# A change to a kernel

A Trainium2 kernel in raw Bass. Each change is traced through the code before it is run; then its result is given, and at the end why.

## The inputs

From the reference program:

~~~python
kernel_name = 'mk_lm_tower_d2_tok_ids768_r4_0ce7c9'
~~~

The reference program's inputs, by name, type and shape:

~~~text
x: int32 [4, 1024]
L0_tok_weight: float32 [192, 50257]
L0_attn_W_qkv: float32 [12, 16, 48]
L0_attn_b_qkv: float32 [12, 48]
L0_attn_W_out: float32 [192, 192]
L0_attn_b_out: float32 [192]
L0_ffn_router_w: float32 [192, 8]
L0_ffn_router_b: float32 [8]
L0_ffn_w1: float32 [8, 192, 512]
L0_ffn_w2: float32 [8, 192, 512]
L0_ffn_w3: float32 [8, 512, 192]
L1_attn_w_qkv: float32 [576, 192]
L1_attn_b_qkv: float32 [576]
L1_attn_w_proj: float32 [192, 192]
L1_attn_b_proj: float32 [192]
L1_attn_projection: float32 [64, 16]
L1_ffn_w_router: float32 [8, 192]
L1_ffn_expert_bias: float32 [8]
L1_ffn_Wg: float32 [8, 384, 192]
L1_ffn_Wu: float32 [8, 384, 192]
L1_ffn_Wd: float32 [8, 192, 384]
L1_ffn_sg: float32 [384, 192]
L1_ffn_su: float32 [384, 192]
L1_ffn_sd: float32 [192, 384]
~~~

## The kernel

This version passes the check below. Parts that the changes do not touch are left out, as marked.

~~~python
from contextlib import ExitStack, contextmanager
import numpy as np
import concourse.bass as bass
from concourse import mybir
F32 = mybir.dt.float32
BF16 = mybir.dt.bfloat16
I32 = mybir.dt.int32
U32 = mybir.dt.uint32
ALU = mybir.AluOpType
ACT = mybir.ActivationFunctionType
AX = mybir.AxisListType
P = 128
D = 192
DB = D - P
B, S = 4, 1024
T = B * S
NT = T // P
CT = 4
CHUNK = CT * P
TB = S // P
H, HD = 12, 16
GH = 4
NG = H // GH
GD = GH * HD
E = 8
EPS = 1e-5
SCALE0 = float(D) ** -0.5
PARTS = 3
Q_STACK = (0, 0, 1, 1, 0, 2)
K_STACK = (0, 1, 0, 1, 2, 0)
SK = len(Q_STACK) * HD
# ... lines 32 to 36 left out
START = 1
@contextmanager
def semaphores(nc):
    taken = []
    def new_sem(name, start=START):
        taken.append(nc.alloc_semaphore(name))
        if start:
            nc.sync.sem_inc(taken[-1], start)
        return taken[-1]
    yield new_sem
# ... lines 47 to 55 left out
def sems(new_sem, names):
    return {n: new_sem(n) for n in names.split()}
# ... lines 58 to 60 left out
        last = nc.vector.bn_stats(stats[:, j, :], tile)
# ... lines 62 to 64 left out
        last = nc.vector.bn_aggr(mv[:, j, :], stats[:, j, :])
# ... lines 66 to 74 left out
        last = nc.vector.tensor_scalar(normed[:, j, :], tile, mv[:, j, 0:1], tmp[:, j:j + 1],
                                       ALU.subtract, ALU.mult)
# ... lines 77 to 85 left out
def load_stacks(eng, s, b, g):
    for which, (stack, order) in enumerate(((s.q_stack, Q_STACK), (s.k_stack, K_STACK))):
        for k, part in enumerate(order):
            src = s.qk_parts[which, part, bass.ds(b * D + g * GD, GD), :]
            eng.dma_start(stack[k * HD:(k + 1) * HD, g, :, :],
                          src.rearrange("(s r) t -> r s t", r=HD)).then_inc(s.loaded[g], 16)
def embed_and_project(nc, a, s):
    with ExitStack() as ctx:
        new_sem = ctx.enter_context(semaphores(nc))
        def sb(name, shape, dt=F32):
            return ctx.enter_context(nc.sbuf_tensor("ep_" + name, shape, dt))
        h, v_nat, ps = s.h, s.v_nat, s.psum
# ... lines 98 to 114 left out
        m = sems(new_sem, "ep_ids ep_weights ep_ones ep_ident ep_qk_ps ep_v_left ep_link ep_pool_link ep_rest")
        two = {n: [new_sem(f"ep_{n}{u}") for u in range(2)] for n in
               ("var", "std", "xn", "xt_ps", "xt", "v_ps", "high", "middle", "low", "sent")}
        gathered = [new_sem(f"ep_gathered{t}", start=0) for t in range(TB)]
# ... lines 119 to 122 left out
        def _(pool):
# ... lines 124 to 129 left out
            for chunk in range(-GATHERED_AHEAD, NT // CT):
                for t in range((chunk + GATHERED_AHEAD) * CT, min((chunk + GATHERED_AHEAD + 1) * CT, NT)):
                    if t >= TB:
                        pool.wait_ge(gathered[t % TB], 16 * (t // TB))
                    pool.indirect_dma_start(out=h[:, t, :], out_offset=None, in_=a["table"],
                                            in_offset=bass.IndirectOffsetOnAxis(ap=ids[:, t:t + 1], axis=0)
                                            ).then_inc(gathered[t % TB], 16)
# ... lines 137 to 160 left out
        def _(dve):
            nc.vector.memset(xt_b[DB:DB + 1, :, :], 1.0).then_inc(m["ep_ones"], 1)
            def tiles_of(u, k):
                return [h[:, k * TB + (u * CT + j), :] for j in range(CT)]
# ... lines 165 to 175 left out
            def split(u, k, r):
# ... lines 177 to 186 left out
            def step(this, prev, nxt):
# ... lines 188 to 191 left out
                split(u, k, 0)
                if nxt:
                    normalise(*nxt, link)
                for half in range(2):
                    dve.wait_ge(two["v_ps"][u], START + 2 * k + half + 1)
                    nc.vector.tensor_copy(v_nat[:, bass.ds(k * TB + u * CT + 2 * half, 2), :],
                                          ps[:, PS_V + half, 0:2 * D].rearrange("p (t d) -> p t d", d=D)
                                          ).then_inc(m["ep_v_left"], 1)
                split(u, k, 1)
                split(u, k, 2)
# ... lines 202 to 207 left out
                act.wait_ge(two["var"][u], START + k + 1)
                nc.scalar.activation(std[:, u], var_eps[:, u], ACT.Sqrt).then_inc(two["std"][u], 1)
            def copy_xt(u, k):
                act.wait_ge(two["xt_ps"][u], START + k + 1)
                act.wait_ge(two["v_ps"][u], START + 2 * k)
                nc.scalar.copy(xt_a[:, u, :], ps[:, PS_XA, :]).then_inc(two["xt"][u], 1)
                nc.scalar.copy(xt_b[0:DB, u, :], ps[0:DB, PS_XB, :]).then_inc(two["xt"][u], 1)
            def start():
                root(0, 0)
                copy_xt(0, 0)
            def step(this, prev, nxt):
                u, k = this
                for r in range(3):
                    act.wait_ge(m["ep_qk_ps"], START + 3 * (2 * k + u) + r + 1)
                    act.wait_ge(two["middle"][u], START + 3 * k)
                    act.wait_ge(two["sent"][u], START + 64 * k)
                    nc.scalar.activation(full[:, u, r, :], ps[:, PS_QK + r, :], ACT.Identity, bias=bias[:, r:r + 1])
                    nc.scalar.activation(parts[:, u, r, 0, :], ps[:, PS_QK + r, :], ACT.Identity,
                                         bias=bias[:, r:r + 1]).then_inc(two["high"][u], 1)
                    if nxt and r == 0:
                        root(*nxt)
                if nxt:
                    copy_xt(*nxt)
            def finish():
                for u in range(2):
                    act.wait_ge(two["sent"][u], START + 64)
                load_stacks(act, s, 0, 0)
            pipeline(act, B, start, step, finish)
        @block.tensor
        def _(pe):
            pe.wait_ge(m["ep_ident"], START + 1)
            pe.wait_ge(m["ep_weights"], START + 80)
            pe.wait_ge(m["ep_ones"], START + 1)
            def transpose(u, k, prev):
                pe.wait_ge(two["xn"][u], START + k + 1)
                if prev:
                    pe.wait_ge(two["xt"][prev[0]], START + 2 * (prev[1] + 1))
                for j in range(CT):
                    nc.tensor.transpose(ps[:, PS_XA, j * P:(j + 1) * P], xn[:, u, j, 0:P], s.ident[:])
                    last = nc.tensor.transpose(ps[0:DB, PS_XB, j * P:(j + 1) * P], xn[:, u, j, P:D], s.ident[:])
                last.then_inc(two["xt_ps"][u], 1)
            def step(this, prev, nxt):
                u, k = this
                pe.wait_ge(two["xt"][u], START + 2 * (k + 1))
                for r in range(3):
                    if prev:
                        pe.wait_ge(two["high"][prev[0]], START + 3 * prev[1] + r + 1)
                    if r < 2:
                        last = nc.tensor.matmul(ps[:, PS_QK + r, :], w_a[:, r, :], xt_a[:, u, :], start=True, stop=True)
                    else:
                        last = nc.tensor.matmul(ps[:, PS_QK + r, :], w_b[:], xt_b[0:DB, u, :], start=True, stop=True)
                    last.then_inc(m["ep_qk_ps"], 1)
                for half in range(2):
                    pe.wait_ge(m["ep_v_left"], START + 2 * (2 * k + u))
                    for j in range(2):
                        toks = slice((2 * half + j) * P, (2 * half + j + 1) * P)
                        dst = ps[:, PS_V + half, j * D:(j + 1) * D]
                        nc.tensor.matmul(dst, xt_a[:, u, toks], wv_a[:], start=True, stop=False)
                        last = nc.tensor.matmul(dst, xt_b[:, u, toks], wv_b[:], start=False, stop=True)
                    last.then_inc(two["v_ps"][u], 1)
                if nxt:
                    transpose(*nxt, this)
            pipeline(pe, B, lambda: transpose(0, 0, None), step, lambda: None)
def softmax_attention(nc, s):
    with ExitStack() as ctx:
        new_sem = ctx.enter_context(semaphores(nc))
        def sb(name, shape, dt=F32):
# ... lines 275 to 298 stand in the diff
        zeros = sb("zeros", [P, D])
        zeroed, zeros_stored = (new_sem("sa_" + n) for n in ("zeroed", "zeros_stored"))
        inv_done, v_init, ones_row = (new_sem("sa_" + n)
                                      for n in ("inv_done", "v_init", "ones_row"))
        LOADS = 2 * len(Q_STACK)
# ... lines 304 to 311 stand in the diff
        def step_units(g, st, last):
            n1, n2 = g + 1, g + 2
            split, tail = [], []
            if st < STEPS - AHEAD:
                if not (last and n1 >= NG):
                    split = max_units(n1 % NG, (AHEAD + st) * PER, (AHEAD + st + 1) * PER)
            elif not (last and n2 >= NG):
                k = st - (STEPS - AHEAD)
                split = max_units(n2 % NG, k * PER, (k + 1) * PER)
            if st == 1 and g > 0:
                tail.append(("out", g - 1, 1))
            if st == TB + 1:
                tail.append(("out", g, 0))
            if st == STEPS - AHEAD + 1 and not (last and n1 >= NG):
                tail += [("rows", n1 % NG, 0), ("rows", n1 % NG, 1)]
            if st == STEPS - 1 and g == NG - 1:
                tail.append(("out", g, 1))
            return split, tail
        def order(last):
            return [u for g in range(NG) for st in range(STEPS) for part in step_units(g, st, last) for u in part]
        RING0 = len(before)
        RING = len(order(False))
        assert RING % SLOTS == 0
        place = {last: {u: n for n, u in enumerate(order(last))} for last in (False, True)}
        def turns(eng, body):
            with eng.Fori(0, B - 1) as b:
                body(b, False)
# ... lines 339 to 349 stand in the diff
                load_stacks(sp, s, 0, g)
            for n in (UNITS, UNITS + 1):
                sp.wait_ge(ring_free[n % SLOTS], START + n // SLOTS + 1)
            load_max(sp, 0, 0)
            sp.wait_ge(zeroed, START + 1)
            for x_rows, n in zip(s.x_rows, (blocks_of(1), blocks_of(2))):
                sp.dma_start(x_rows[0:n * P, :].rearrange("(n p) d -> p n d", p=P),
                             zeros[:].unsqueeze(1).to_broadcast([P, n, D])).then_inc(zeros_stored, 16)
            def sequence(b, last):
                for g in range(NG):
                    if not (last and g == NG - 1):
                        n1, b1 = ((g + 1) % NG, b + (g + 1) // NG)
                        for half in range(2):
                            r, k = uses(b, place[last][("rows", n1, half)])
                            sp.wait_ge(ring_free[r], START + k + 1)
# ... lines 365 to 371 stand in the diff
        @block.gpsimd
        def _(pool):
            nc.gpsimd.memset(v_ext[:], 0.0).then_inc(v_init, 1)
            pool.wait_ge(v_init, START + 1)
            nc.gpsimd.memset(v_ext[:, :, :, :, HD:HD + 1], 1.0).then_inc(v_init, 1)
            pool.wait_ge(v_init, START + 2)
            nc.gpsimd.memset(kst[SK:SK + 1, :, :, :], 1.0).then_inc(ones_row, 1)
            pool.wait_ge(ones_row, START + 1)
            with pool.Fori(0, B) as b:
                for g in range(NG):
                    pool.wait_ge(pv_done[g], START + STEPS * b)
                    src = v_nat[:, bass.ds(b * TB, TB), g * GD:(g + 1) * GD]
                    nc.gpsimd.tensor_copy(v_ext[:, g, :, :, 0:HD], src.rearrange("p t (s d) -> p t s d", s=GH)
                                          ).then_inc(v_ready[g], 1)
        @block.vector
# ... lines 387 to 397 stand in the diff
                                            ALU.mult).then_inc(ring_free[r], 1)
                else:
                    half = unit[2]
                    heads = slot.rearrange("p (i s w) -> p i s w", s=GH, w=W)
                    nc.vector.reciprocal(inv[:, half], heads[:, :, :, HD]).then_inc(inv_done, 1)
                    dve.wait_ge(inv_done, START + b * 2 * NG + 2 * g + half + 1)
                    dst = attn[:, bass.ds(b * TB + half * IT, IT), g * GD:(g + 1) * GD]
                    nc.vector.tensor_tensor(dst.rearrange("p i (s d) -> p i s d", s=GH), heads[:, :, :, 0:HD],
                                            inv[:, half].unsqueeze(3).to_broadcast([P, IT, GH, HD]),
                                            ALU.mult).then_inc(ring_free[r], 1)
            def combine(g, turn, n):
# ... lines 409 to 415 stand in the diff
                if unit[0] == "rows" and unit[2] == 0:
                    combine(unit[1], lambda i: (i % SLOTS, i // SLOTS), n - 1)
                consume(0, n, unit, n % SLOTS, n // SLOTS)
            def sequence(b, last):
                units = order(last)
                newest = {unit[1]: max(i for i, u in enumerate(units[:n]) if u[:2] == ("max", unit[1]))
                          for n, unit in enumerate(units) if unit[0] == "rows"}
                combine_at = {g: min(last_max + SLOTS, place[last][("rows", g, 0)]) for g, last_max in newest.items()}
                for n, unit in enumerate(units):
                    r, k = uses(b, n)
                    for g, last_max in newest.items():
                        if n == combine_at[g]:
                            combine(g, lambda i: uses(b, i), last_max)
                    if unit[0] == "rows":
                        dve.wait_ge(max_stored[unit[1]], START + 16 * (b + 1 if unit[1] == 0 else b))
                    consume(b, n, unit, r, k)
            turns(dve, sequence)
# ... lines 433 to 449 stand in the diff
                if k_half >= 2:
                    r, k = uses(b, place[last][("out", g - 1, half)])
                else:
                    r, k = uses(b - 1, place[False][("out", NG - 1, half)])
                act.wait_ge(ring_full[r], START + k + 1)
                nc.scalar.copy(out_t[:, half, :], ps[:, OUT, :]).then_inc(out_copied[half], 1)
            def sequence(b, last):
                for g in range(NG):
                    for st in range(STEPS):
                        exps(b, g, st)
                        if st == 0 and g > 0:
                            copy_out(b, g - 1, 1, last)
                        if st == TB:
                            copy_out(b, g, 0, last)
                copy_out(b, NG - 1, 1, last)
# ... lines 465 to 497 stand in the diff
                half, kt = st // TB, st % TB
                if st == 0:
# ... lines 500 to 506 stand in the diff
                last.then_inc(pv_done[g], 1)
            for n, unit in enumerate(before):
                if unit[0] == "max" and unit[2:] == (0, 0, 0):
                    pe.wait_ge(loaded[unit[1]], START + 16 * LOADS)
                if unit[0] == "rows":
# ... lines 512 to 533 stand in the diff
                                unit = left.pop(0)
                                ug = unit[1]
                                if unit[2:] == (0, 0, 0):
                                    pe.wait_ge(loaded[ug], START + 16 * LOADS * ((b if ug > g else b + 1) + 1))
                                produce(b, unit, *uses(b, n))
                                n += 1
                        for unit in tail:
                            if unit[0] == "rows":
                                pe.wait_ge(max_done[unit[1]], START + (b + 1 if unit[1] == 0 else b) + 1)
                            produce(b, unit, *uses(b, n))
                            n += 1
            turns(pe, sequence)
def close_attention(nc, a, s, layer):
    with ExitStack() as ctx:
        new_sem = ctx.enter_context(semaphores(nc))
        def sb(name, shape, dt=F32):
            return ctx.enter_context(nc.sbuf_tensor(f"ca{layer}_" + name, shape, dt))
        h, attn, ps = s.h, s.attn, s.psum
        router = a[f"w{layer}_router"]
        RB = router.shape[0] - P
        wo_a = sb("wo_a", [P, D])
        wo_b = sb("wo_b", [DB + 1, D])
        wr_a = sb("wr_a", [P, E])
        wr_b = sb("wr_b", [RB, E])
        rows = sb("rows", [P, 2, CT, D])
        rows_ta = sb("rows_ta", [P, 2, CHUNK])
        rows_tb = sb("rows_tb", [DB + 1, 2, CHUNK])
        x2 = sb("x2", [P, 2, CT, D])
        x2_ta = sb("x2_ta", [P, 2, CHUNK])
        x2_tb = sb("x2_tb", [DB + 1, 2, CHUNK])
        stats = sb("stats", [P, 2, CT, 6])
        mv = sb("mv", [P, 2, CT, 2])
        var_eps = sb("var_eps", [P, 2, CT])
        std = sb("std", [P, 2, CT])
        tmp = sb("tmp", [P, 2, CT])
        weights, ones, chain = (new_sem(f"ca{layer}_{n}") for n in ("weights", "ones", "chain"))
        two = {n: [new_sem(f"ca{layer}_{n}{u}") for u in range(2)] for n in
               ("rows", "rows_ps", "rows_act", "out_ps", "var", "std", "x2", "x2_ps", "x2_act", "x2_dve",
                "logits_ps", "logits", "kept", "added")}
        nc.all_engine_barrier()
        block = ctx.enter_context(nc.Block())
        PS_A, PS_B, PS_O, PS_XA, PS_XB, PS_L = 0, 1, 2, 4, 5, 6
        @block.sync
        def _(sp):
            for dst, src in ((wo_a[:], a[f"w{layer}_out"][0:P, :]), (wo_b[:], a[f"w{layer}_out"][P:D + 1, :]),
                             (wr_a[:], router[0:P, :]), (wr_b[:], router[P:, :])):
                sp.dma_start(dst, src).then_inc(weights, 16)
            for dst, src in s.expert_weights:
                sp.dma_start(dst, src).then_inc(s.experts_loaded, 16)
        def before(sem, u, k):
            return (sem[1], START + k) if u == 0 else (sem[0], START + k + 1)
        def tiles_of(chunk, first=0, n=CT):
            u, k = chunk
            return bass.ds(k * TB + (u * CT + first), n)
        @block.gpsimd
        def _(pool):
            def take(u, k):
                pool.wait_ge(two["rows_ps"][u], START + k)
                pool.nop(nofuse=True)
                nc.gpsimd.tensor_copy(rows[:, u], attn[:, tiles_of((u, k)), :]).then_inc(two["rows"][u], 1)
                pool.wait_ge(two["rows"][u], START + k + 1)
            def keep(u, k):
                pool.wait_ge(two["x2"][u], START + k + 1)
                pool.nop(nofuse=True)
                nc.gpsimd.tensor_copy(attn[:, tiles_of((u, k)), :], x2[:, u]).then_inc(two["kept"][u], 1)
            def step(this, prev, nxt):
                if nxt:
                    take(*nxt)
# ... lines 602 to 605 left out
        def _(dve):
# ... lines 607 to 617 left out
            def step(this, prev, nxt):
# ... lines 619 to 628 left out
                tiles = [h[:, k * TB + (u * CT + j), :] for j in range(CT)]
# ... lines 630 to 718 left out
def route(nc, a, s, layer, k_top):
    with ExitStack() as ctx:
        new_sem = ctx.enter_context(semaphores(nc))
        def sb(name, shape, dt=F32):
            return ctx.enter_context(nc.sbuf_tensor(f"ro{layer}_" + name, shape, dt))
        NBLK, KT = blocks_of(k_top), k_top * NT
        BEFORE = LEAD * layer
        ps = s.psum
# ... lines 727 to 737 left out
        scores = sb("scores", [P, NT, E])
# ... lines 739 to 755 left out
        m = {n: new_sem(f"ro{layer}_{n}") for n in
# ... lines 757 to 779 left out
        def _(act):
            act.wait_ge(m["shifted"], START + 1)
            nc.scalar.activation(exps[:], shifted[:], ACT.Exp).then_inc(m["exps"], 1)
        @block.vector
        def _(dve):
# ... lines 785 to 788 left out
            link(nc.vector.tensor_reduce(top[:], s.logits[:], AX.X, ALU.max))
# ... lines 790 to 792 left out
            link(nc.vector.tensor_reduce(total[:], exps[:], AX.X, ALU.add))
            link(nc.vector.reciprocal(total[:], total[:]))
            link(nc.vector.tensor_tensor(scores[:], exps[:], over(total[:].unsqueeze(2), te), ALU.mult))
            ranked = scores
            if layer == 1:
                dve.wait_ge(m["bias"], START + 16)
                link(nc.vector.tensor_tensor(choice[:], scores[:], over(bias[:].unsqueeze(1), te), ALU.add))
# ... lines 800 to 815 left out
            else:
                for k in range(k_top):
                    dve.wait_ge(m["chosen"], START + k + 1)
                    link(nc.vector.tensor_tensor(picked[:], scores[:], chosen[:, k], ALU.mult))
                    link(nc.vector.tensor_reduce(s.gate[:, k, :], picked[:], AX.X, ALU.add))
# ... lines 821 to 845 left out
            link(nc.vector.tensor_reduce(place_f[:], place[:], AX.X, ALU.add))
# ... lines 847 to 853 left out
            link(nc.vector.tensor_reduce(routed, reached[:], AX.X, ALU.add))
            link(nc.vector.tensor_scalar(routed, routed, float(E - 1), None, ALU.min))
            link(nc.vector.tensor_copy(s.owner[:, 0:NBLK + 2 * BEFORE], owner[:]))
def experts(nc, a, s, layer, k_top, x_rows, y_rows, out):
    with ExitStack() as ctx:
        new_sem = ctx.enter_context(semaphores(nc))
        def sb(name, shape, dt=F32):
            return ctx.enter_context(nc.sbuf_tensor(f"ex{layer}_" + name, shape, dt))
# ... lines 862 to 869 left out
        PAIRS = LAST + FIRST
        ps = s.psum
# ... lines 872 to 879 left out
        (loaded, x_ps, xt_done, half_done, gate_ps, silu_done, up_ps, g_done, g_ps, g_t_done, y_ps, y_done, stored,
         w_b_done, rows_placed) = (new_sem(f"ex{layer}_{n}") for n in (
             "loaded", "x_ps", "xt", "half", "gate_ps", "silu", "up_ps", "g", "g_ps", "g_t", "y_ps", "y", "stored",
             "w_b", "rows_placed"))
        scattered = [new_sem(f"ex{layer}_scattered{i}", start=0) for i in range(8)]
        if layer == 1:
            PAIR, BUFS = 2, 4
            ROUNDS = NT // (BUFS * PAIR)
            rows = sb("rows", [P, BUFS, k_top, PAIR, D])
            landed = [[new_sem(f"ex_landed{p}_{i}", start=0) for i in range(k_top * PAIR)] for p in range(BUFS)]
            weighted, out_stored = (new_sem("ex_" + n) for n in ("weighted", "out_stored"))
            summed = [new_sem(f"ex_summed{p}") for p in range(BUFS)]
# ... lines 892 to 931 left out
        def _(sp):
# ... lines 933 to 949 left out
            if layer == 1:
                for i in range(0, NT // PAIR, 2):
                    for p in (i % BUFS, (i + 1) % BUFS):
                        sp.wait_ge(summed[p], START + k_top * (i // BUFS + 1))
                    first, n = i * PAIR, 2 * PAIR
                    sp.dma_start(out[first * P:(first + n) * P, :].rearrange("(t p) d -> p t d", p=P),
                                 s.h[:, first:first + n, :]).then_inc(out_stored, 16)
# ... lines 957 to 978 left out
        def _(dve):
# ... lines 980 to 1004 left out
            def mix(n):
# ... lines 1006 to 1008 left out
                pair = slice(n * PAIR, (n + 1) * PAIR)
                for k in range(k_top):
                    weight = s.gate[:, k, pair].unsqueeze(2).to_broadcast([P, PAIR, D])
                    nc.vector.tensor_tensor(rows[:, p, k], rows[:, p, k], weight, ALU.mult).then_inc(weighted, 1)
                for k in range(k_top):
                    dve.wait_ge(weighted, START + k_top * n + k + 1)
                    dve.wait_ge(summed[p], START + k_top * c + k)
                    nc.vector.tensor_tensor(s.h[:, pair, :], s.h[:, pair, :], rows[:, p, k], ALU.add
# ... lines 1017 to 1121 left out
def relu_attention(nc, a, s, y_rows):
    with ExitStack() as ctx:
        new_sem = ctx.enter_context(semaphores(nc))
        def sb(name, shape, dt=F32):
            return ctx.enter_context(nc.sbuf_tensor("ra_" + name, shape, dt))
        h, attn, ps = s.h, s.attn, s.psum
        V1 = HD + 1
        HH = H // 2
        PAIRS = H // 2
        PA = P // (2 * HD)
        FA = 2 * PA * M_FEAT
        FB = H * M_FEAT - FA
        NORM = float(HD) ** -0.25
        CTX, SLOTS = 4, 3
        PS_XA, PS_XB = 6, 3
        OUT = (7, 6)
# ... lines 1138 to 1161 left out
        landed = [[new_sem(f"ra_landed{u}_{j}", start=0) for j in range(CT)] for u in range(2)]
        mixed = [new_sem(f"ra_mixed{u}") for u in range(2)]
        weights, ones, halved, chain, inv_done = (new_sem("ra_" + n) for n in
                                                  ("weights", "ones", "halved", "chain", "inv_done"))
        ring_full, ring_act, ring_dve = ([new_sem(f"ra_{n}{i}") for i in range(SLOTS)]
                                         for n in ("ring_full", "ring_act", "ring_dve"))
        var, ln_std, normed, xt_full, xt = ([new_sem(f"ra_{n}{u}") for u in range(2)] for n in
                                            ("var", "std", "normed", "xt_full", "xt"))
        context_full, context_ready, accumulated = (new_sem("ra_" + n) for n in
                                                    ("context_full", "context_ready", "accumulated"))
        out_full = [new_sem(f"ra_out_full{i}") for i in range(2)]
        out_free = [new_sem(f"ra_out_free{i}") for i in range(2)]
        nc.all_engine_barrier()
        block = ctx.enter_context(nc.Block())
        UNITS = ([("qk", r, "act") for r in range(3)] + [("v", i, "act") for i in range(CT)] + [("qf", p, "dve") for p in range(PAIRS)]
                 + [("kf", i, "dve") for i in range(2 * CT)])
        assert 2 * len(UNITS) % SLOTS == 0
        PER_BODY = 2 * len(UNITS) // SLOTS
        def readers(eng, n_last):
            return [sum(1 for n in range(n_last) if n % SLOTS == i and UNITS[n % len(UNITS)][2] == eng)
                    for i in range(SLOTS)]
        TOTAL = {eng: readers(eng, 2 * len(UNITS)) for eng in ("act", "dve")}
        ring_free = {"act": ring_act, "dve": ring_dve}
        def at(kind, i, u):
            return u * len(UNITS) + [x[:2] for x in UNITS].index((kind, i))
        def full(b, n):
            return ring_full[n % SLOTS], START + PER_BODY * b + n // SLOTS + 1
        def left(b, n):
            eng = UNITS[n % len(UNITS)][2]
            return ring_free[eng][n % SLOTS], START + TOTAL[eng][n % SLOTS] * b + readers(eng, n + 1)[n % SLOTS]
        def wait_left(eng, b, numbers):
            newest = {(UNITS[n % len(UNITS)][2], n % SLOTS): n for n in sorted(numbers)}
            for n in newest.values():
                eng.wait_ge(*left(b, n))
# ... lines 1196 to 1202 left out
        def _(pool):
            nc.gpsimd.memset(context[:], 0.0).then_inc(ones, 1)
            pool.wait_ge(ones, START + 1)
            nc.gpsimd.memset(v_ext[:, :, :, :, HD:V1], 1.0).then_inc(ones, 1)
            for t in range(NT):
                u, k = t // CT % 2, t // TB
# ... lines 1209 to 1214 left out
        def _(dve):
# ... lines 1216 to 1219 left out
            def features(b, n, dst):
                dve.wait_ge(*full(b, n))
                nc.vector.tensor_scalar(dst, ps[:, n % SLOTS, 0:dst.shape[-1]], 0.0, KERNEL_EPS, ALU.max, ALU.add
                                        ).then_inc(ring_dve[n % SLOTS], 1)
            def tiles_of(u, k):
                return [h[:, k * TB + (u * CT + j), :] for j in range(CT)]
            def close_experts(u, k, link):
                for j in range(CT):
                    dve.wait_ge(landed[u][j], 16 * (k + 1))
                chunk = bass.ds(k * TB + u * CT, CT)
# ... lines 1230 to 1245 left out
            def step(this, prev, nxt):
# ... lines 1247 to 1249 left out
                for i in range(2):
                    dve.wait_ge(out_full[i], START + TB // 2 * k)
                for p in range(PAIRS):
                    features(k, at("qf", p, u), q_feat[:, p, u * CHUNK:(u + 1) * CHUNK])
                for j in range(CT):
                    dve.wait_ge(accumulated, START + TB * k + max(u * CT + j - 1, 0))
                    features(k, at("kf", 2 * j, u), k_feat[:, j % 2, 0:FA])
                    features(k, at("kf", 2 * j + 1, u), k_feat[:, j % 2, FA:])
# ... lines 1258 to 1260 left out
            def copy_contexts(k):
                dve.wait_ge(accumulated, START + TB * (k + 1))
# ... lines 1263 to 1271 left out
            def divide(k):
                for t in range(TB):
                    i = t % 2
                    dve.wait_ge(out_full[i], START + TB // 2 * k + t // 2 + 1)
                    heads = ps[:, OUT[i], 0:H * V1].rearrange("p (h v) -> p h v", v=V1)
                    nc.vector.reciprocal(inv[:, i, :], heads[:, :, HD]).then_inc(inv_done, 1)
                    dve.wait_ge(inv_done, START + TB * k + t + 1)
                    nc.vector.tensor_tensor(attn[:, k * TB + t, :].rearrange("p (h d) -> p h d", d=HD),
                                            heads[:, :, 0:HD], inv[:, i, :].unsqueeze(2).to_broadcast([P, H, HD]),
# ... lines 1281 to 1283 left out
        def _(act):
# ... lines 1285 to 1293 left out
            def step(this, prev, nxt):
                u, k = this
                for n, (kind, i, eng) in enumerate(UNITS):
                    if eng != "act":
                        continue
                    n += u * len(UNITS)
                    slot = n % SLOTS
                    act.wait_ge(*full(k, n))
                    if kind == "qk":
                        ins = nc.scalar.activation(qk[:, u, i, :], ps[:, slot, :], ACT.Identity,
                                                   bias=half_bias[:, i:i + 1], scale=NORM)
                    else:
                        ins = nc.scalar.copy(v_ext[:, u, i, :, 0:HD],
                                             ps[:, slot, 0:D].rearrange("p (h d) -> p h d", d=HD))
                    ins.then_inc(ring_act[slot], 1)
# ... lines 1309 to 1317 left out
        def _(pe):
            pe.wait_ge(weights, START + 112)
            pe.wait_ge(halved, START + 2)
            def slot_left(b, n):
                slot = n % SLOTS
                for eng in ("act", "dve"):
                    count = readers(eng, n)[slot]
                    if n >= SLOTS:
                        if UNITS[(n - SLOTS) % len(UNITS)][2] == eng:
                            pe.wait_ge(ring_free[eng][slot], START + TOTAL[eng][slot] * b + count)
                    else:
                        pe.wait_ge(ring_free[eng][slot], START + TOTAL[eng][slot] * b)
            def unit(b, u, kind, i):
                n = at(kind, i, u)
                slot = n % SLOTS
                slot_left(b, n)
                if kind == "qk":
                    nc.tensor.matmul(ps[:, slot, :], w_a[:, i, :], xt_a[:, u, :], start=True, stop=False)
                    last = nc.tensor.matmul(ps[:, slot, :], w_b[:, i, :], xt_b[0:DB, u, :], start=False, stop=True)
                elif kind == "v":
                    toks = slice(i * P, (i + 1) * P)
                    nc.tensor.matmul(ps[:, slot, 0:D], xt_a[:, u, toks], wv_a[:], start=True, stop=False)
                    last = nc.tensor.matmul(ps[:, slot, 0:D], xt_b[:, u, toks], wv_b[:], start=False, stop=True)
                elif kind == "qf":
                    if i < PA:
                        last = nc.tensor.matmul(ps[:, slot, :], feat_a[:, i * P:(i + 1) * P], qk[:, u, 0, :],
                                                start=True, stop=True)
                    else:
                        last = nc.tensor.matmul(ps[:, slot, :], feat_b[:, 0, (i - PA) * P:(i - PA + 1) * P],
                                                qk[:, u, 2, :], start=True, stop=True)
                else:
                    toks = slice(i // 2 * P, (i // 2 + 1) * P)
                    if i % 2 == 0:
                        last = nc.tensor.matmul(ps[:, slot, 0:FA], qk[:, u, 1, toks], feat_a[:], start=True, stop=True)
                    else:
                        last = nc.tensor.matmul(ps[:, slot, 0:FB], qk[:, u, 2, toks], feat_b[:, 1, :],
                                                start=True, stop=True)
                last.then_inc(ring_full[slot], 1)
            def accumulate(b, u, j):
                t = u * CT + j
                needed = [at("kf", 2 * j, u), at("kf", 2 * j + 1, u)]
                if j == 0:
                    needed += [at("v", i, u) for i in range(CT)]
# ... lines 1361 to 1363 left out
                for p in range(PAIRS):
                    bank, col = p // (PAIRS // 2), p % (PAIRS // 2) * HH * V1
                    heads = slice(bank * HH, (bank + 1) * HH)
                    last = nc.tensor.matmul(ps[:, CTX + bank, col:col + HH * V1], k_feat[:, j % 2, p * P:(p + 1) * P],
                                            v_ext[:, u, j, heads, :].rearrange("p h v -> p (h v)"),
                                            start=(t == 0 and col == 0), stop=(t == TB - 1), skip_group_check=True)
                last.then_inc(accumulated, 1)
            def transpose(u, k, this):
                pe.wait_ge(normed[u], START + k + 1)
                if this:
                    pe.wait_ge(xt[this[0]], START + 2 * (this[1] + 1))
                    pe.wait_ge(out_free[1], START + TB // 2 * this[1])
                for j in range(CT):
                    nc.tensor.transpose(ps[:, PS_XA, j * P:(j + 1) * P], xn[:, u, j, 0:P], s.ident[:])
                    last = nc.tensor.transpose(ps[0:DB, PS_XB, j * P:(j + 1) * P], xn[:, u, j, P:D], s.ident[:])
                last.then_inc(xt_full[u], 1)
            def outputs(k, nxt):
                pe.wait_ge(context_ready, START + k + 1)
                wait_left(pe, k, [at("qf", p, u) for p in range(PAIRS) for u in range(2)])
                for t in range(TB):
                    i = t % 2
                    pe.wait_ge(out_free[i], START + TB // 2 * k + t // 2)
                    if t == 1 and nxt:
                        pe.wait_ge(xt[nxt[0]], START + 2 * (nxt[1] + 1))
                    for p in range(PAIRS):
                        bank = p // (PAIRS // 2)
                        last = nc.tensor.matmul(ps[:, OUT[i], bank * HH * V1:(bank + 1) * HH * V1],
# ... lines 1391 to 1393 left out
            def step(this, prev, nxt):
# ... lines 1395 to 1400 left out
                wait_left(pe, k, [at("qk", i, u) for i in range(3)])
# ... lines 1402 to 1405 left out
                for j in range(CT):
# ... lines 1407 to 1409 left out
                    elif u == 0:
                        transpose(*nxt, this)
                    accumulate(k, u, j)
                if u == 1:
                    if nxt:
                        transpose(*nxt, this)
                    outputs(k, nxt)
# ... lines 1417 to 1420 left out
def expert_weights(nc, a, layer):
    up_a, up_b, down = (a[f"e{layer}_{n}"] for n in ("up_a", "up_b", "down"))
    with ExitStack() as ctx:
        new_sem = ctx.enter_context(semaphores(nc))
        def sb(name, shape):
            return ctx.enter_context(nc.sbuf_tensor(f"w_e{layer}_{name}", shape, F32))
        tiles = sb("up_a", up_a.shape), sb("up_b", [P] + list(up_b.shape[2:])), sb("down", down.shape)
        full, half = tiles[0], tiles[1]
        loads = [(full[:, 0], up_a[:, 0]), (full[0:DB, 1], up_a[DB:P, 1]), (full[DB:P, 1], up_b[:, 1]),
                 (half[DB:P], up_b[:, 0]), (half[0:DB], up_a[0:DB, 1]), (tiles[2][:], down)]
        yield tiles, loads, new_sem(f"experts{layer}_loaded")
def tower(nc, a, out):
    with ExitStack() as ctx:
        def sb(name, shape, dt=F32):
            return ctx.enter_context(nc.sbuf_tensor(name, shape, dt))
# ... lines 1436 to 1449 left out
        with (semaphores(nc) as new_sem, nc.sbuf_tensor("v_nat", [P, NT, D], F32) as s.v_nat,
              nc.sbuf_tensor("q_stack", [SK + 1, NG, GH, S], BF16) as s.q_stack,
              nc.sbuf_tensor("k_stack", [SK + 1, NG, GH, S], BF16) as s.k_stack):
            s.loaded = [new_sem(f"stacks_loaded{g}") for g in range(NG)]
# ... lines 1454 to 1463 left out
def _layouts(x, L0_tok_weight, L0_attn_W_qkv, L0_attn_b_qkv, L0_attn_W_out, L0_attn_b_out, L0_ffn_router_w,
# ... lines 1465 to 1473 left out
    for hd in range(H):
        at = slice(hd * HD, (hd + 1) * HD)
        for k in range(3):
            blocks[k, at, at] = L0_attn_W_qkv[hd, :, k * HD:(k + 1) * HD]
    bq, bk, bv = (np.asarray(L0_attn_b_qkv)[:, k * HD:(k + 1) * HD].reshape(D) for k in range(3))
    q1, k1, v1 = (np.asarray(L1_attn_w_qkv)[k * D:(k + 1) * D].T for k in range(3))
    bq1, bk1, bv1 = (np.asarray(L1_attn_b_qkv)[k * D:(k + 1) * D] for k in range(3))
    feat = np.zeros((H, HD, H, M_FEAT), f)
    for hd in range(H):
        feat[hd, :, hd, :] = np.asarray(L1_attn_projection).T
    feat = feat.reshape(D, H * M_FEAT)
    feat_b = np.zeros((2, P, (H - P // HD) * M_FEAT), f)
    feat_b[0, :DB] = feat[P:, P // HD * M_FEAT:]
    feat_b[1, DB:] = feat[P:, P // HD * M_FEAT:]
# ... lines 1488 to 1492 left out
    return {
# ... lines 1494 to 1507 left out
        "feat_a": np.ascontiguousarray(feat[:P, :P // HD * M_FEAT]),
# ... lines 1509 to 1527 left out
~~~

## The check

Each version is built for the chip and then run in the instruction-level simulator with its race detector on. The run must end, and the outputs must be finite and agree with the reference within bounds. A version can fail by a data race, a semaphore race, a deadlock, NaN or inf, wrong values, a read of memory that it has not written, or a refusal by the build. The simulator fills memory that was never written with NaN and refuses most reads of bytes that still belong to an earlier tile.

## Change 1, to the kernel above

~~~diff
--- before.py
+++ after.py
@@ -275,24 +275,28 @@
             return ctx.enter_context(nc.sbuf_tensor("sa_" + name, shape, dt))
         ps, v_nat, attn = s.psum, s.v_nat, s.attn
         HALF = 512
-        SLOTS = 3
-        OUT = 4 + SLOTS
+        SCORES = 3
+        SLOTS, WIDE = 2, 2
+        RING_AT = SCORES
+        OUT = RING_AT + SLOTS * WIDE
         STEPS = 2 * TB
+        HEADS_BATCH = NG * GH * STEPS
         W = 32
         IT = HALF // P
         qst, kst, loaded = s.q_stack, s.k_stack, s.loaded
         v_ext = sb("v_ext", [P, NG, TB, GH, W])
         probs = sb("probs", [P, 2, GH, HALF])
         out_t = sb("out_t", [P, 2, HALF])
-        half_max = sb("half_max", [P, NG, GH, TB, 2])
-        row_max = sb("row_max", [P, NG, GH, TB])
+        half_max = sb("half_max", [P, NG, 2, TB, GH])
+        row_max = sb("row_max", [P, NG, TB, GH])
         max_rows = sb("max_rows", [HD, NG, 2, P], BF16)
         inv = sb("inv", [P, 2, IT, GH])
         max_dram = nc.dram_tensor("max_rows_dram", [NG, GH * TB, P], BF16, kind="Internal").ap()
         def per_group(name):
             return [new_sem(f"sa_{name}{g}") for g in range(NG)]
         max_stored, max_loaded, v_ready = map(per_group, ("max_stored", "max_loaded", "v_ready"))
-        scores_done, exp_done, pv_done, max_done = map(per_group, ("scores_done", "exp_done", "pv_done", "max_done"))
+        pv_done, max_done = map(per_group, ("pv_done", "max_done"))
+        scores_done, exp_done = (new_sem("sa_" + n) for n in ("scores_done", "exp_done"))
         ring_full = [new_sem(f"sa_ring_full{r}") for r in range(SLOTS)]
         ring_free = [new_sem(f"sa_ring_free{r}") for r in range(SLOTS)]
         out_copied = [new_sem(f"sa_out_copied{r}") for r in range(2)]
@@ -304,8 +308,8 @@
         nc.all_engine_barrier()
         block = ctx.enter_context(nc.Block())
         def max_units(g, first, last):
-            return [("max", g, k // (2 * TB), k // 2 % TB, k % 2) for k in range(first, last)]
-        UNITS = GH * TB * 2
+            return [("max", g, WIDE * (k // (2 * TB)), k // 2 % TB, k % 2) for k in range(first, last)]
+        UNITS = GH // WIDE * TB * 2
         AHEAD = 5
         PER = UNITS // STEPS
         before = max_units(0, 0, UNITS) + [("rows", 0, 0), ("rows", 0, 1)] + max_units(1, 0, AHEAD * PER)
@@ -339,11 +343,14 @@
             body(B - 1, True)
         def uses(b, n):
             return (RING0 + n) % SLOTS, RING // SLOTS * b + (RING0 + n) // SLOTS
+        def score_bank(g, st, hd):
+            return (GH * (STEPS * g + st) + hd) % SCORES
+        assert GH * STEPS * NG % SCORES == 0
         def load_max(sp, g, b):
             sp.dma_start(max_dram[g].rearrange("(u k) t -> k u t", u=2), max_rows[:, g, :, :]).then_inc(max_stored[g], 16)
             sp.wait_ge(max_stored[g], START + 16 * (b + 1))
-            sp.dma_start(qst[SK:SK + 1, g, :, :].rearrange("o s t -> o (s t)"),
-                         max_dram[g].rearrange("(o k) t -> o (k t)", o=1)).then_inc(max_loaded[g], 16)
+            sp.dma_start(qst[SK:SK + 1, g, :, :].rearrange("o s (q t) -> o s q t", t=P),
+                         max_dram[g].rearrange("(o q s) t -> o s q t", o=1, s=GH)).then_inc(max_loaded[g], 16)
         @block.sync
         def _(sp):
             for g in range(1, NG):
@@ -365,7 +372,7 @@
                             sp.nop(nofuse=True)
                         load_max(sp, n1, b1)
                     if not last:
-                        sp.wait_ge(scores_done[g], START + 2 * STEPS * (b + 1))
+                        sp.wait_ge(scores_done, START + HEADS_BATCH * b + GH * STEPS * (g + 1))
                         load_stacks(sp, s, b + 1, g)
             turns(sp, sequence)
             sp.wait_ge(zeros_stored, START + 32)
@@ -387,11 +394,12 @@
         def _(dve):
             def consume(b, n, unit, r, k):
                 kind, g = unit[0], unit[1]
-                slot = ps[:, 4 + r, :]
+                at = RING_AT + WIDE * r
+                slot = ps[:, at, :]
                 dve.wait_ge(ring_full[r], START + k + 1)
                 if kind == "max":
                     hd, qt, half = unit[2:]
-                    nc.vector.tensor_reduce(half_max[:, g, hd, qt, half:half + 1], slot, AX.X,
+                    nc.vector.tensor_reduce(half_max[:, g, half, qt, hd:hd + WIDE], ps[:, at:at + WIDE, :], AX.X,
                                             ALU.max).then_inc(ring_free[r], 1)
                 elif kind == "rows":
                     nc.vector.tensor_scalar(max_rows[:, g, unit[2], :], slot[0:HD, 0:P], -1.0, None,
@@ -409,7 +417,7 @@
                 for i in range(n - SLOTS + 1, n + 1):
                     r, k = turn(i)
                     dve.wait_ge(ring_free[r], START + k + 1)
-                nc.vector.tensor_tensor(row_max[:, g], half_max[:, g, :, :, 0], half_max[:, g, :, :, 1],
+                nc.vector.tensor_tensor(row_max[:, g], half_max[:, g, 0], half_max[:, g, 1],
                                         ALU.max).then_inc(max_done[g], 1)
             nc.vector.memset(zeros[:], 0.0).then_inc(zeroed, 1)
             for n, unit in enumerate(before):
@@ -433,17 +441,17 @@
         @block.scalar
         def _(act):
             def exps(b, g, st):
-                for pair in range(2):
-                    act.wait_ge(scores_done[g], START + 2 * STEPS * b + 2 * st + pair + 1)
-                    if pair == 0:
+                for hd in range(GH):
+                    act.wait_ge(scores_done, START + HEADS_BATCH * b + GH * (STEPS * g + st) + hd + 1)
+                    if hd == 0:
                         if st >= 2:
                             act.wait_ge(pv_done[g], START + STEPS * b + st - 1)
                         elif g > 0:
                             act.wait_ge(pv_done[g - 1], START + STEPS * b + STEPS - 1 + st)
                         else:
                             act.wait_ge(pv_done[NG - 1], START + STEPS * b)
-                    nc.scalar.activation(probs[:, st % 2, 2 * pair:2 * pair + 2, :], ps[:, 2 * pair:2 * pair + 2, :],
-                                         ACT.Exp, scale=SCALE0).then_inc(exp_done[g], 1)
+                    nc.scalar.activation(probs[:, st % 2, hd, :], ps[:, score_bank(g, st, hd), :],
+                                         ACT.Exp, scale=SCALE0).then_inc(exp_done, 1)
             def copy_out(b, g, half, last):
                 act.wait_ge(pv_done[g], START + STEPS * b + TB * (half + 1))
                 k_half = 2 * g + half
@@ -465,33 +473,36 @@
             turns(act, sequence)
         @block.tensor
         def _(pe):
-            def scores(b, g, st, pair, follows):
+            def scores(b, n, first):
+                st, hd = n // GH, n % GH
+                g, st = st // STEPS, st % STEPS
                 half, kt = st // TB, st % TB
-                if pair == 0 and st == 0:
+                if hd == 0 and st == 0:
                     pe.wait_ge(loaded[g], START + 16 * LOADS * (b + 1))
                     pe.wait_ge(max_loaded[g], START + 16 * (b + 1))
-                if follows is not None:
-                    pe.wait_ge(exp_done[follows[0]], START + follows[1] + pair + 1)
-                for hd in (2 * pair, 2 * pair + 1):
-                    last = nc.tensor.matmul(ps[:, hd, :], kst[:, g, hd, kt * P:(kt + 1) * P],
-                                            qst[:, g, hd, half * HALF:(half + 1) * HALF], start=True, stop=True)
-                last.then_inc(scores_done[g], 1)
+                if n >= SCORES or not first:
+                    pe.wait_ge(exp_done, START + HEADS_BATCH * b + n - SCORES + 1)
+                nc.tensor.matmul(ps[:, score_bank(g, st, hd), :], kst[:, g, hd, kt * P:(kt + 1) * P],
+                                 qst[:, g, hd, half * HALF:(half + 1) * HALF], start=True, stop=True
+                                 ).then_inc(scores_done, 1)
             def produce(b, unit, r, k):
                 kind, g = unit[0], unit[1]
                 pe.wait_ge(ring_free[r], START + k)
+                at = RING_AT + WIDE * r
                 if kind == "max":
                     hd, qt, half = unit[2:]
-                    last = nc.tensor.matmul(ps[:, 4 + r, :], qst[0:SK, g, hd, qt * P:(qt + 1) * P],
-                                            kst[0:SK, g, hd, half * 512:(half + 1) * 512], start=True, stop=True)
+                    for i in range(WIDE):
+                        last = nc.tensor.matmul(ps[:, at + i, :], qst[0:SK, g, hd + i, qt * P:(qt + 1) * P],
+                                                kst[0:SK, g, hd + i, half * 512:(half + 1) * 512], start=True, stop=True)
                 elif kind == "rows":
-                    heads = row_max[:, g].rearrange("p s t -> p (s t)")
-                    last = nc.tensor.transpose(ps[0:HD, 4 + r, 0:P], heads[:, unit[2] * HD:(unit[2] + 1) * HD],
+                    heads = row_max[:, g].rearrange("p t s -> p (t s)")
+                    last = nc.tensor.transpose(ps[0:HD, at, 0:P], heads[:, unit[2] * HD:(unit[2] + 1) * HD],
                                                s.ident[:])
                 else:
                     half = unit[2]
                     pe.wait_ge(out_copied[half], START + NG * b + g + 1)
                     for i in range(IT):
-                        last = nc.tensor.transpose(ps[:, 4 + r, i * P:(i + 1) * P],
+                        last = nc.tensor.transpose(ps[:, at, i * P:(i + 1) * P],
                                                    out_t[:, half, i * P:(i + 1) * P], s.ident[:])
                 last.then_inc(ring_full[r], 1)
             def times_v(b, g, st):
@@ -500,7 +511,7 @@
                     pe.wait_ge(v_ready[g], START + b + 1)
                 if kt == 0:
                     pe.wait_ge(out_copied[1 - half], START + NG * b + g + half)
-                pe.wait_ge(exp_done[g], START + 2 * STEPS * b + 2 * st + 2)
+                pe.wait_ge(exp_done, START + HEADS_BATCH * b + GH * (STEPS * g + st + 1))
                 for hd in range(GH):
                     last = nc.tensor.matmul(ps[hd * W:(hd + 1) * W, OUT, :], v_ext[:, g, kt, hd, :],
                                             probs[:, st % 2, hd, :], start=(kt == 0), stop=(kt == TB - 1))
@@ -512,22 +523,24 @@
                     pe.wait_ge(max_done[unit[1]], START + 1)
                 produce(0, unit, n % SLOTS, n // SLOTS)
             pe.wait_ge(ones_row, START + 1)
-            for pair in range(2):
-                scores(0, 0, 0, pair, None)
-            ORDER = ("scores", "maxima", "scores", "maxima", "maxima", "outputs", "maxima")
+            SCORES_AHEAD = GH + 2
+            for n in range(SCORES_AHEAD):
+                scores(0, n, True)
+            ORDER = ("score", "score", "outputs", "score", "maxima", "score", "maxima")
+            LAST_ORDER = ("score", "outputs", "score", "score", "maxima", "score", "maxima")
             def sequence(b, last):
                 n = 0
                 for g in range(NG):
                     for st in range(STEPS):
                         split, tail = step_units(g, st, last)
-                        final = last and g == NG - 1 and st == STEPS - 1
-                        nb, ng, nst = (b, g, st + 1) if st + 1 < STEPS else (b + (g + 1) // NG, (g + 1) % NG, 0)
-                        pair, left = 0, list(split)
-                        for what in ORDER:
-                            if what == "scores":
-                                if not final:
-                                    scores(nb, ng, nst, pair, (g, 2 * STEPS * b + 2 * st))
-                                pair += 1
+                        ahead, left = GH * (STEPS * g + st) + SCORES_AHEAD, list(split)
+                        for what in LAST_ORDER if g == NG - 1 and st == STEPS - 1 else ORDER:
+                            if what == "score":
+                                if ahead < HEADS_BATCH:
+                                    scores(b, ahead, False)
+                                elif not last:
+                                    scores(b + 1, ahead - HEADS_BATCH, False)
+                                ahead += 1
                             elif what == "outputs":
                                 times_v(b, g, st)
                             elif left:
~~~

### Trace

1. The hunks in order.
 - Constants: score banks 0-2, ring slots of two banks at 3-4 and 5-6, OUT=3+4=7. `half_max` becomes [P,NG,2,TB,GH] and `row_max` [P,NG,TB,GH]. `scores_done` and `exp_done` become single semaphores.
 - `max_units` yields head pairs, UNITS=32.
 - `score_bank` is new, and the `qst` max-row DMA is re-indexed.
 - SP waits on the cumulative `scores_done`.
 - DVE reduces two banks at once, and `combine` uses the new axes.
 - ACT does one exp per head.
 - PE gets scores by running number, WIDE matmuls per max unit, a new transpose view and a new `times_v` wait.
 - The PE loop runs six scores ahead, with ORDER and LAST_ORDER.

2. Bank map: 3 score banks + 2*2 ring banks + OUT fill banks 0-7 exactly. Each matmul output is 512 fp32, one bank. Do any two roles share a bank? Ring ends at 6, OUT is 7, so no. `half_max` and `row_max` keep their element counts, so SBUF does not grow.

3. Ring counts. `before` has 32+2+5*2=44 units, so RING0=44. Per group, steps 0-10 give 22 units of n1 and steps 11-15 give 10 of n2, PER being 2. With 6 rows and 6 outs, RING=96+12=108. `RING % SLOTS`=0, so `uses` gives slot (44+n)%2 and turn 54b+(44+n)//2, continuing 22 per slot from `before`. In copy_out, `uses(b - 1, ...)` at b=0 for the last unit n=107 gives -54+75=21, so it asks for START+22, which the 44 early units reach. The negative turn closes.

4. Max units. k=0 gives (0,0,0); k=16 gives (2,0,0); k=31 gives (2,7,1). PE writes `ps[:, at + i, :]` for heads hd and hd+1 and only the second matmul increments `ring_full`. Could DVE read the first bank early? The Trainium skill's TensorE page states that matmuls complete in program order, so the increment covers both. DVE reduces `ps[:, at:at + WIDE, :]`, [P,2,512], along X into `half_max[:, g, half, qt, hd:hd + WIDE]`, [P,2]. All 2*8*4 entries are written before use.

5. `combine`. It waits on `ring_free` for units n-1 and n, one per slot; each slot semaphore is monotone, so every earlier reduction has landed. In `before`, n-1=31 waits on 30 and 31. In the loop `combine_at` is at most last_max+2, both waited units having been issued. In the last batch at g=1 no n2 units follow, so rows sits at last_max+1 and `min` picks that. PE waits on `max_done` before the transpose. Closed.

6. Max-row layout. `row_max[:, g]` flattens as t*4+s. Rows unit u transposes columns u*16..u*16+15; the DMA stores row u*16+k, hence DRAM row q*4+s. The load views it `"(o q s) t -> o s q t"` into `qst[SK:SK+1]` as [1,4,8,128], column q*128+t. Head 2, tile 5 is DRAM row 22 both ways. Shapes agree and both sides are BF16. SP's first wait uses n=32,33, which are the rows units.

7. Score banks. Score n uses n%3, and 192%3=0 keeps that across batches. PE waits `exp_done` for START+192b+n-2, that is, exp n-3, the last reader of that bank. At n=0 of batch 1 it asks START+190: scores 0..189 exponentiated, the last being 189, in bank 0. Correct. In the prologue n=0,1,2 skip the wait and n=3,4,5 need exps 0..2, whose only other wait, `pv_done[NG - 1]` at START, is met. ACT waits for the exact score number. Inside the block both semaphores have one incrementing engine.

8. Does the deeper lead make a cycle with `probs`? In step t, PE issues scores 4t+6 and 4t+7, then `times_v(t)`, then 4t+8 and 4t+9. Score 4t+7 needs exp 4t+4, step t+1 head 0, which needs the V product of t-1: already issued. Scores 4t+8 and 4t+9 need exps 4t+5 and 4t+6, same step. At group boundaries the waits `STEPS - 1 + st` count 15 for st=0 and 16 for st=1, the same pattern.

9. Batch boundary: exps of g=0, st=0 require all 16 V products of group 2. At step 47, LAST_ORDER issues only score 194 before `outputs`; it needs exp 191 of step 47 itself. Score 195 needs exp 0 of the next batch but comes after the V product. The cycle that ORDER would form is avoided.

10. ACT's copies between exps. After exps(g,0) comes copy_out(g-1,1), needing `times_v` of g-1 step 15. PE's first block behind that copy is 4t+7 at step (g,0), after that product was issued. After exps(g,8), copy_out(g,0) needs product 7, also issued. Their `ring_full` targets are units emitted at least several steps earlier. `times_v` at kt=0 waits for the copy, which needs nothing later. The final copy(2,1) precedes exps of the next batch and only needs product 47. Closed.

11. Group start. Score 64(g+1) now falls in step 14, since 4*14+6=62, and waits on `max_loaded`. The rows units are in the step 12 tail, after both step-11 units that carry DVE past `combine_at`. DVE then consumes rows and SP stores and loads. SP's preceding wait in that queue is `scores_done` for group g-1, already complete. No cycle.

12. Overwriting stacks. SP waits START+192b+64(g+1) before `load_stacks(b+1,g)`. That count means every score through group g; the group's max matmuls precede them on PE. Lookahead scores of the next group raise the count only after those. The max row of `qst` for n1 is reloaded after SP has made the same wait for n1's previous batch. Loads needed by max unit (0,0,0) at step 11 come from an earlier SP iteration.

13. `times_v` waits START+192b+4(16g+st+1), all four heads. A step holds two max units and both orders offer two maxima slots, so `n` follows `order()`; tail units come afterwards, as there. In the last batch, scores of 192 and above are skipped.

14. Weighing: no fault found. The riskiest new access is score 195 crossing the batch on a reused bank; LAST_ORDER together with the `exp_done` wait for n-3 closes it. The forecast is that the version passes, with residual doubt over the omitted lines.

Verdict before the run: it passes the check (chance of passing: 88 in 100).

### Result

The version passed the check.

## Why change 1 passed

A near version deadlocked:

~~~text
DeadlockException: Deadlock detected!
simulate(): machine quiescent with 8 timeline(s) still parked — deadlock:
  Core 0: PE waits for ACT, ACT waits for PE.
  The program has branches, so an instruction said to be still to come may never run.
  Core 0: PE is stuck at I-5031 (Matmult, kernel.py:485): sa_exp_done (Sem119) is 193 and must be >= 194. ACT I-2066 (Activation, kernel.py:453) adds 1 on each pass of its loop, and ACT is stuck in that loop at I-2943; 383 more instructions would add to it.
[cut]
~~~

From that version to this one:

~~~diff
--- before.py
+++ after.py
@@ -528,4 +528,5 @@
                 scores(0, n, True)
             ORDER = ("score", "score", "outputs", "score", "maxima", "score", "maxima")
+            LAST_ORDER = ("score", "outputs", "score", "score", "maxima", "score", "maxima")
             def sequence(b, last):
                 n = 0
@@ -534,5 +535,5 @@
                         split, tail = step_units(g, st, last)
                         ahead, left = GH * (STEPS * g + st) + SCORES_AHEAD, list(split)
-                        for what in ORDER:
+                        for what in LAST_ORDER if g == NG - 1 and st == STEPS - 1 else ORDER:
                             if what == "score":
                                 if ahead < HEADS_BATCH:
~~~

The weak place is the batch boundary, where score 195 reuses the bank of score 192. PE's wait is `START + HEADS_BATCH * b + n - SCORES + 1`. For `scores(1, 3, False)` that is 1+192+3-3+1 = 194, the exp of head 0 of the next batch. ACT cannot run that exp before `copy_out(b, NG - 1, 1, last)` and its own wait on `pv_done[NG - 1]`, both of which need the V product of step 47.

The near version used `ORDER` at step 47, so scores 194 and 195 preceded "outputs", and PE queued the V product behind a wait that needs it. The message matches: `sa_exp_done` is 193 = START+192, so all exps of the first batch are done, and the Matmult needs 194. The instruction where ACT stuck is not described; likely it is that copy.

`LAST_ORDER` puts "outputs" after one score. Score 194 needs 193, an exp of step 47 itself, so the product is issued and ACT can go on. Elsewhere `ORDER` is safe: inside a group score 4t+7 needs only products through t-1, and at a boundary with g > 0 the exps of st 0 ask for 15 products.

The deciding rule comes from the code: a wait on PE's queue must not depend on work issued later on that queue.

On a chip. No chip run of this version is shown, and a pass in the simulator leaves that open.

The trace in hindsight. Step 9 decided it: it placed score 195's need for the first exp of the next batch, and the V product that this exp needs, and said that `ORDER` would form the cycle there. The near run shows exactly that. Step 10 adds the copy in front of that exp, which "only needs product 47". Recounted: 44 units before the loop, a ring of 108, START+22 for the early turn, score 64(g+1) in step 14, START+190 for score 0 of batch 1; all agree. None rested on a guess; the doubt over left-out lines in step 14 is settled for this check by the pass.

To carry over. When a producer is made to run further ahead into fewer banks, list at each loop boundary which consumer step frees each reused bank and which product that consumer waits for, and check that the product is issued earlier on the producer's own queue.
